# Closing stage of the second layer for both batches: PSUM banks paired into two-bank tensors, pooling split into probability and carry halves, carry residuals moved to GpSimd, and the tail reordered across engines

A Trainium2 kernel in raw Bass, reviewed for correctness before it was run.

## The reference

~~~python
import numpy as np
import jax
import jax.numpy as jnp
def _softmax(x, axis=-1):
    return jax.nn.softmax(x, axis=axis)
def _gelu(x):
    return jax.nn.gelu(x, approximate=True)
def _silu(x):
    return jax.nn.silu(x)
def _sigmoid(x):
    return jax.nn.sigmoid(x)
def _layernorm(x, axis=-1, eps=1e-05):
    m = jnp.mean(x, axis=axis, keepdims=True)
    v = jnp.var(x, axis=axis, keepdims=True)
    return (x - m) / jnp.sqrt(v + eps)
def _scatter_add(tgt, idx, src, axis=0):
    return tgt.at[idx].add(src)
def _segment_sum(src, seg, n):
    return jax.ops.segment_sum(src, seg, n)
kernel_name = 'mk_cond_resid_d2_seqx_r4_969e3c'
def setup_inputs(seed: int=0):
    np.random.seed(seed)
    _w = jnp.asarray
    def _rec_inputs():
        import jax
        import jax.numpy as jnp
        _rk = jax.random.key(seed)
        x = -0.0005207 + 1.001 * jax.random.normal(jax.random.fold_in(_rk, 1), (2, 1024, 256), jnp.float32)
        _lenS = 1024 - jax.random.randint(jax.random.fold_in(_rk, 7), (2,), 0, max(1, 1024 // 4) + 1, jnp.int32)
        _lenS2 = 1024 - jax.random.randint(jax.random.fold_in(_rk, 8), (2,), 0, max(1, 1024 // 4) + 1, jnp.int32)
        fside_Bx8_0 = jax.random.uniform(jax.random.fold_in(_rk, 11), (2, 8), jnp.float32, 0.0, 0.556406)
        condB_sharedgateprob = jax.random.uniform(jax.random.fold_in(_rk, 12), (2,), jnp.float32, 0.0, 0.794948)
        itok_B_0_2 = jax.random.randint(jax.random.fold_in(_rk, 13), (2,), 0, 3, jnp.int32)
        return (x, fside_Bx8_0, condB_sharedgateprob, itok_B_0_2)
    x, fside_Bx8_0, condB_sharedgateprob, itok_B_0_2 = _rec_inputs()
    def _L0_cond_setup():
        import jax, jax.numpy as jnp
        import numpy as np
        E, B, S, D, F = (8, 2, 256, 256, 1024)
        key = jax.random.key(seed)
        ks = jax.random.split(key, 9)
        sc_d = 1.0 / np.sqrt(D)
        sc_f = 1.0 / np.sqrt(F)
        hidden_states = jax.random.normal(ks[0], (B, S, D), dtype=jnp.float32)
        gating_probs = jax.nn.softmax(jax.random.normal(ks[1], (B, E), dtype=jnp.float32), axis=-1)
        shared_gate_prob = jax.nn.sigmoid(jax.random.normal(ks[2], (B, 1), dtype=jnp.float32))
        Wg = jax.random.normal(ks[3], (E, D, F), dtype=jnp.float32) * sc_d
        Wu = jax.random.normal(ks[4], (E, D, F), dtype=jnp.float32) * sc_d
        Wd = jax.random.normal(ks[5], (E, F, D), dtype=jnp.float32) * sc_f
        Sg = jax.random.normal(ks[6], (D, F), dtype=jnp.float32) * sc_d
        Su = jax.random.normal(ks[7], (D, F), dtype=jnp.float32) * sc_d
        Sd = jax.random.normal(ks[8], (F, D), dtype=jnp.float32) * sc_f
        return {'hidden_states': hidden_states, 'gating_probs': gating_probs, 'shared_gate_prob': shared_gate_prob, 'Wg': Wg, 'Wu': Wu, 'Wd': Wd, 'Sg': Sg, 'Su': Su, 'Sd': Sd}
    _L0_cond_all = _L0_cond_setup()
    _L0_cond_in = {k: v for k, v in _L0_cond_all.items() if k in ('Wg', 'Wu', 'Wd', 'Sg', 'Su', 'Sd')}
    del _L0_cond_all
    def _L1_cond_setup():
        import jax, jax.numpy as jnp
        import numpy as np
        NEG_INF = -1e+30
        key = jax.random.key(seed)
        k1, k2, k3, k4, k5 = jax.random.split(key, 5)
        B, S, D, A = (16, 256, 256, 64)
        hidden = jax.random.normal(k1, (B, S, D), dtype=jnp.float32)
        W1 = jax.random.normal(k2, (D, A), dtype=jnp.float32) / np.sqrt(D)
        b1 = jax.random.normal(k3, (A,), dtype=jnp.float32) * 0.01
        v = jax.random.normal(k4, (A,), dtype=jnp.float32) / np.sqrt(A)
        prompt_type_ids = jax.random.randint(k5, (B,), 0, 3, dtype=jnp.int32)
        return {'hidden': hidden, 'W1': W1, 'b1': b1, 'v': v, 'prompt_type_ids': prompt_type_ids}
    _L1_cond_all = _L1_cond_setup()
    _L1_cond_in = {k: v for k, v in _L1_cond_all.items() if k in ('W1', 'b1', 'v')}
    del _L1_cond_all
    return {'x': x, 'fside_Bx8_0': fside_Bx8_0, 'condB_sharedgateprob': condB_sharedgateprob, 'itok_B_0_2': itok_B_0_2, 'L0_cond_Wg': _L0_cond_in['Wg'], 'L0_cond_Wu': _L0_cond_in['Wu'], 'L0_cond_Wd': _L0_cond_in['Wd'], 'L0_cond_Sg': _L0_cond_in['Sg'], 'L0_cond_Su': _L0_cond_in['Su'], 'L0_cond_Sd': _L0_cond_in['Sd'], 'L1_cond_W1': _L1_cond_in['W1'], 'L1_cond_b1': _L1_cond_in['b1'], 'L1_cond_v': _L1_cond_in['v']}
def reference(x, fside_Bx8_0, condB_sharedgateprob, itok_B_0_2, L0_cond_Wg, L0_cond_Wu, L0_cond_Wd, L0_cond_Sg, L0_cond_Su, L0_cond_Sd, L1_cond_W1, L1_cond_b1, L1_cond_v):
    import jax
    import jax.numpy as jnp
    def _L0_cond_ref(hidden_states, gating_probs, shared_gate_prob, Wg, Wu, Wd, Sg, Su, Sd):
        import jax, jax.numpy as jnp
        import numpy as np
        E, B, S, D, F = (8, 2, 256, 256, 1024)
        h = hidden_states
        g = jnp.einsum('bsd,edf->ebsf', h, Wg)
        u = jnp.einsum('bsd,edf->ebsf', h, Wu)
        expert_outs = jnp.einsum('ebsf,efd->ebsd', jax.nn.silu(g) * u, Wd)
        expert_output = jnp.einsum('be,ebsd->bsd', gating_probs, expert_outs)
        shared = jnp.einsum('bsf,fd->bsd', jax.nn.silu(h @ Sg) * (h @ Su), Sd)
        sg = shared_gate_prob[:, :, None]
        return (1.0 - sg) * expert_output + sg * shared
    def _L1_cond_ref(hidden, W1, b1, v, prompt_type_ids):
        import jax, jax.numpy as jnp
        import numpy as np
        NEG_INF = -1e+30
        B, S, D = hidden.shape
        attn_in = jnp.tanh(jnp.einsum('bsd,da->bsa', hidden, W1) + b1)
        scores = jnp.einsum('bsa,a->bs', attn_in, v)
        idx = jnp.arange(S)
        j = idx[:, None]
        l = idx[None, :]
        prefix_m = l <= j
        postfix_m = l >= j
        cloze_m = l != j
        pt = prompt_type_ids[:, None, None]
        mask = jnp.where(pt == 0, prefix_m[None], jnp.where(pt == 1, postfix_m[None], cloze_m[None]))
        masked_scores = jnp.where(mask, scores[:, None, :], NEG_INF)
        p = jax.nn.softmax(masked_scores, axis=-1)
        cnt = jnp.sum(mask, axis=-1).astype(hidden.dtype)
        pooled = jnp.einsum('bjl,bld->bjd', p, hidden) / cnt[..., None]
        return pooled
    x = x + _L0_cond_ref(x, fside_Bx8_0, condB_sharedgateprob[:, None], L0_cond_Wg, L0_cond_Wu, L0_cond_Wd, L0_cond_Sg, L0_cond_Su, L0_cond_Sd)
    x = x + _L1_cond_ref(x, L1_cond_W1, L1_cond_b1, L1_cond_v, itok_B_0_2)
    return x
_drawn_inputs = setup_inputs
def setup_inputs(seed=0):
    import zlib
    import numpy as np
    out = dict(_drawn_inputs(seed))
    spreads = {}
    factors = {'L1_cond_W1': 19.605, 'L1_cond_b1': 64.0, 'L1_cond_v': 38.561}
    for name, (base, spread) in spreads.items():
        noise = np.random.default_rng([zlib.crc32(name.encode()), seed]).standard_normal(out[name].shape)
        drawn = base * np.exp(spread * noise) if base else spread * noise
        out[name] = jnp.asarray(drawn.astype(out[name].dtype))
    for name, factor in factors.items():
        out[name] = (out[name] * factor).astype(out[name].dtype)
    return out
~~~

## The kernel before

This version passed the check below.

Parts that the change does not touch are left out, as marked.

~~~python
from contextlib import ExitStack
from math import prod
import concourse.bass as bass
from concourse import mybir
F32 = mybir.dt.float32
F32R = mybir.dt.float32r
I32 = mybir.dt.int32
ALU = mybir.AluOpType
ACT = mybir.ActivationFunctionType
AX_X = mybir.AxisListType.X
P = 128
BANK = 512
NEG_INF = -1e30
XQ = {1: 0, 2: 1, 7: 2, 6: 3, 4: 4, 5: 5, 3: 6}
WQ = {1: 0, 2: 1, 3: 2, 5: 3, 7: 4, 6: 5, 4: 6}
NP = 7
def cond_resid_kernel(nc, x, fside, shared_gate, prompt_type, Wg, Wu, Wd, Sg, Su, Sd, W1, b1, v, out):
    B, S, D = x.shape
    E, _, F = Wg.shape
    A = W1.shape[1]
    KD = D // P
    NT = S // BANK
    NJ = S // P
    NEXP = E + 1
    FT = F // P
    CHUNK = 4
    FIRST = 8
    LAST = 12
    PAIR = 2
    LAG = 2
    HB = LAG + 1
    RING = 6
    RAWS = 2
    JB = BANK // D
    NB = NJ // JB
    PIECE = 2
    XA = D + 2
    LANES = (0, 32, 64)
    LANE = 32
# ... lines 40 to 52 left out
    NU, NG = len(uses), len(groups)
# ... lines 54 to 67 left out
    out_dram = out.rearrange("b (h j p) d -> b h p j d", p=P, j=PIECE)
    with ExitStack() as ctx:
        base = (nc.sbuf_base + 511) // 512 * 512
        cursor = [base]
        def place(name, shape, dt, offset):
            return nc.alloc_sbuf_tensor_at(name, shape, dt, offset=offset)
        def sb(name, shape, dt=F32):
            offset = cursor[0]
            cursor[0] += (prod(shape[1:]) * 4 + 31) // 32 * 32
            return place(name, shape, dt, offset)
        def bank(name):
            return ctx.enter_context(nc.psum_tensor(name, [P, BANK], F32))
        def sem(name):
            return ctx.enter_context(nc.semaphore(name))
        xT = sb("xT", [P, B, KD, S])
        l1_at = []
        xs_hi, xs_lo = [], []
        for b in range(B):
            l1_at.append(cursor[0])
            xs_hi.append(sb(f"xs_hi{b}", [P, NP, BANK], F32R))
            xs_lo.append(sb(f"xs_lo{b}", [P, NP, BANK], F32R))
            cursor[0] = l1_at[b] + 5 * S * 4 + (NJ * XA * 4 + 511) // 512 * 512 + S * 4
        s_tmp = [place(f"s_tmp{n}", [P, BANK], F32, l1_at[n // 2] + (2 * NP + n % 2) * BANK * 4) for n in range(4)]
        raw = sb("raw", [P, RAWS, 8, PAIR * P])
        raw_d = sb("raw_d", [P, RAWS, PAIR, D])
# ... lines 93 to 175 left out
            attnT.append(place(f"attnT{b}", [P, BANK], F32, at))
            at += BANK * 4
            carry.append(place(f"carry{b}", [P, S], F32, at))
            at += S * 4
            for name, where in (("row", row), ("row_self", row_self), ("row_before", row_before),
                                ("row_after", row_after), ("neg", neg)):
                where.append(place(f"{name}{b}", [P, P], F32, at))
                at += P * 4
            neg_r.append(place(f"neg_r{b}", [2 * LANE, P], F32R, at))
            at += P * 4
            x1.append(place(f"x1_{b}", [P, NJ, XA], F32, at))
            assert at + NJ * XA * 4 <= l1_at[b] + 5 * S * 4 + (NJ * XA * 4 + 511) // 512 * 512 + S * 4
        acc = [[bank(f"acc{d}{t}") for t in range(NT)] for d in range(KD)]
        g_ps = bank("g_ps")
        e_ps = bank("e_ps")
        v_ps = [bank(f"v_ps{i}") for i in range(2)]
        x_loaded = [[sem(f"x_loaded{b}{i}") for i in range(NJ // PIECE)] for b in range(B)]
        gates_loaded = sem("gates_loaded")
        l1_loaded = sem("l1_loaded")
        ones_ready = sem("ones_ready")
        blank_ready = sem("blank_ready")
        warm_done = sem("warm_done")
        ident_ready = sem("ident_ready")
        const_step = sem("const_step")
        gate_step = sem("gate_step")
        xT_done = sem("xT_done")
        xT_copied = sem("xT_copied")
        xT_own = sem("xT_own")
# ... lines 204 to 259 left out
        stored = sem("stored")
        DVE_L1 = {}
        def dve_steps(b, *names):
            for name in names:
                DVE_L1[name, b] = len(DVE_L1) + 1
        HEAD = 2
        BLOCKS = ("blkmax", "diag", "before", "after")
        JOINS = ("bias", "max1", "max2")
        CARRIED = ("carg", "earg", "cmax")
        EDIAG = tuple(f"ediag{at}" for at in LANES)
        MAXIMA = ("neg", "negr", "negl", "neg0", "neg1")
        dve_steps(0, *BLOCKS, *JOINS, *CARRIED, *MAXIMA, "parg0", "parg1", *EDIAG)
        dve_steps(1, *BLOCKS, *JOINS, *CARRIED, *MAXIMA, *EDIAG, "parg0", "parg1")
        dve_steps(0, *(f"{n}{j}" for j in range(NJ) for n in ("den", "rden")))
        dve_steps(1, *(f"{n}{j}" for j in range(NJ) for n in ("den", "rden")))
        L1_AT = end_of_b[0] + LAG + 1
        X1 = [[e_ps, g_ps, g_ps, e_ps], [g_ps, e_ps, g_ps, e_ps]]
        COL = e_ps[:, 0:NJ]
        ROW = [ps[:, 0:P] for ps in (g_ps, acc[0][NT - 1])]
        BLK = [ps[:, 0:NJ] for ps in (e_ps, acc[1][NT - 1])]
        MAXB = [[e_ps, e_ps], [acc[d][NT - 1] for d in range(KD)]]
        SUM = [ps[:, 0:XA] for ps in (v_ps[0], g_ps)]
        POOLED = [v_ps[1], *(acc[d][0] for d in range(KD)), v_ps[0]]
        def weights(n):
            hi, lo = (wq_hi, wq_lo) if n % RING < RING // 2 else (wq_hi2, wq_lo2)
            return hi[:, n % RING % (RING // 2)], lo[:, n % RING % (RING // 2)]
        CONST_STEPS = 2 * NT + 2 + 4 + 2 + 1 + 3 + 1 + 1 + 1 + 1 + 6 + 3 + 3 + B * (2 + 4 + 6 + 3)
        SQ = {5: 0, 7: 1, 6: 2, 3: 3}
        BLOCK = {1: (0, 0), 2: (0, 1), 4: (1, 1)}
        ROUNDED = ((1, 2, 4, 7, 6, 5, 3), (1, 2, 7, 6, 4, 5, 3))
        COPIED = (1, 4, 2)
        def sum_of(b, q):
            if b == 0:
                return {7: acc[0][1], 5: v_ps[1], 6: acc[0][0], 3: acc[1][0]}[q][:]
            return s_tmp[SQ[q]][:]
# ... lines 295 to 301 left out
        block = ctx.enter_context(nc.Block())
        def load_w(queue, m, w, tiles, rows, sem):
            e, f = uses[m * PAIR]
            n = len(tiles)
# ... lines 306 to 317 left out
        def load_x(queue, b, i):
            queue.dma_start(x_nat[:, b, i * PIECE:(i + 1) * PIECE, :], x_dram[b, i]).then_inc(x_loaded[b][i], 16)
        @block.sync
        def _(sp):
# ... lines 322 to 345 left out
            for b in range(B):
                for i in range(NJ // PIECE):
                    sp.wait_ge(out_done, b * NJ + (i + 1) * PIECE)
                    sp.dma_start(out_dram[b, i], x_nat[:, b, i * PIECE:(i + 1) * PIECE, :]).then_inc(stored, 16)
            sp.wait_ge(stored, 16 * B * NJ // PIECE)
        @block.gpsimd
        def _(pool):
            steps = [0]
            t_steps = [0]
            def const(ins):
                steps[0] += 1
                ins.then_inc(const_step, 1)
                pool.wait_ge(const_step, steps[0])
            def t_made(ins):
                t_steps[0] += 1
                ins.then_inc(t_step, 1)
                pool.wait_ge(t_step, t_steps[0])
            nc.gpsimd.memset(zero[:], 0.0).then_inc(ones_ready, 1)
            nc.gpsimd.memset(ones[:], 1.0).then_inc(ones_ready, 1)
            pool.wait_ge(ones_ready, 2)
            nc.gpsimd.affine_select(out=ident[:], in_=ones[:], compare_op=ALU.is_equal, fill=0.0, base=0,
                                    pattern=[[1, P]], channel_multiplier=-1).then_inc(ident_ready, 1)
            def split(src, hi, lo, n, hi_done, hi_count, lo_done):
                nc.gpsimd.tensor_tensor(hi, src, zero[:, 0:1].unsqueeze(2).broadcast_to([P, n, P]),
                                        ALU.add).then_inc(hi_done, 1)
                pool.wait_ge(hi_done, hi_count)
                nc.gpsimd.tensor_tensor(lo, src, hi.bitcast(F32), ALU.subtract).then_inc(lo_done, 1)
# ... lines 373 to 379 left out
            def split_d(n):
# ... lines 381 to 385 left out
                nc.gpsimd.tensor_tensor(wd_hi[:, n % RING, :], raw_d[:, s, j, :], zero[:, 0:1].broadcast_to([P, D]),
                                        ALU.add).then_inc(d_hi_done, 1)
                pool.wait_ge(d_hi_done, n + 1)
                nc.gpsimd.tensor_tensor(wd_lo[:, n % RING, :], raw_d[:, s, j, :], wd_hi[:, n % RING, :].bitcast(F32),
                                        ALU.subtract).then_inc(d_split, 1)
            def combine_pair(m):
                s = m % RAWS
                if m:
                    pool.wait_ge(staged_g[s], (m // RAWS + 1) * 16)
                    pool.wait_ge(staged_u[s], (m // RAWS + 1) * 16)
                    combine(s, slice(0, PAIR * P))
                    return
                hi, lo = weights(0)
                w = raw[:, s, :, 0:P]
                pool.wait_ge(first_g, 16)
                split(w[:, 1:3, :], hi[:, 0:2, :], lo[:, 0:2, :], 2, gu0_hi_done, 1, gu0_split)
                pool.wait_ge(first_u, 16)
                combine(s, slice(0, P))
                split(w[:, 3:8, :], hi[:, 2:NP, :], lo[:, 2:NP, :], NP - 2, gu_hi_done, 1, gu_split)
                pool.wait_ge(staged_g[s], 16)
                pool.wait_ge(staged_u[s], 16)
                combine(s, slice(P, PAIR * P))
            def constants():
# ... lines 409 to 429 left out
            def flags():
                pool.wait_ge(l1_loaded, (2 + 2 * NT) * 16)
                const(nc.gpsimd.tensor_copy(ptype[:], ptype_i[:]))
                const(nc.gpsimd.tensor_scalar(is_pre[:], ptype[:], 0.0, None, ALU.is_equal))
# ... lines 434 to 456 left out
            def make_gates():
                pool.wait_ge(gates_loaded, 2 * 16)
                nc.gpsimd.tensor_scalar(sg_rest[:], sg[:], -1.0, 1.0, ALU.mult, ALU.add).then_inc(gate_step, 1)
                nc.gpsimd.tensor_copy(gates[:, :, E:NEXP], sg[:].unsqueeze(2)).then_inc(gate_step, 1)
                pool.wait_ge(gate_step, 2)
                nc.gpsimd.tensor_tensor(gates[:, :, 0:E], probs[:], sg_rest[:].unsqueeze(2).broadcast_to([P, B, E]),
                                        ALU.mult).then_inc(gate_step, 1)
            EXTRA = {13: constants, 17: flags, 21: lambda: masks(0), 25: lambda: masks(1)}
            combine_pair(0)
            for n in range(NU):
                if n in EXTRA:
                    EXTRA[n]()
                if n % PAIR == 0 and n + PAIR < NU:
                    combine_pair(n // PAIR + 1)
                if n == 0:
                    make_gates()
                split_d(n)
            assert steps[0] == CONST_STEPS
            for b in range(B):
                pool.wait_ge(p_done[3], end_of_b[b] + 1)
                nc.gpsimd.memset(x1[b][:, :, D:XA], 1.0).then_inc(x1_ones, 1)
                nc.gpsimd.memset(e_diag[b][:], 0.0).then_inc(diag_zeroed, 1)
        @block.scalar
        def _(act):
            load_x(act, 0, 1)
            load_w(act, 0, Wg, (0,), slice(1, 3), first_g)
            load_w(act, 0, Wu, (0,), slice(0, 4, 3), first_u)
            act.wait_ge(ones_ready, 2)
            nc.scalar.activation(warm[:], zero[:], ACT.Silu).then_inc(warm_done, 1)
            def copy_xT(b, *blocks):
                for t, k in blocks:
                    act.wait_ge(xT_done, (b * NT + t) * KD + k + 1)
                    nc.scalar.activation(xT[:, b, k, t * BANK:(t + 1) * BANK], acc[k][t][:],
                                         ACT.Copy).then_inc(xT_copied, 1)
            def round_x(b, q):
                if q in SQ:
                    act.wait_ge(s_done[b], SQ[q] + 1)
                elif b == 0:
                    act.wait_ge(xT_done, BLOCK[q][0] * KD + BLOCK[q][1] + 1)
                nc.scalar.activation(xs_hi[b][:, XQ[q], :], x_source(b, q), ACT.Copy).then_inc(xs_hi_done[b], 1)
            def round_w(n):
# ... lines 498 to 500 left out
                elif n >= RING // 2:
                    act.wait_ge(xT_done, B * KD * NT)
                s, j = n // PAIR % RAWS, n % PAIR
                part = slice(2 if n == 1 else 0, NP)
                nc.scalar.activation(weights(n)[0][:, part, :], raw[:, s, 1 + part.start:8, j * P:(j + 1) * P],
                                     ACT.Copy).then_inc(gu_hi_done, 1)
            def seed(i):
# ... lines 508 to 510 left out
                elif i == 1:
                    act.wait_ge(xs_split[0], XQ[5] + 1)
                nc.scalar.activation(v_ps[i % 2][:], g_ps[:], ACT.Copy).then_inc(seeded, 1)
            def gate_first(i):
                act.wait_ge(p_done[2], i + 1)
                if i >= 2:
                    act.wait_ge(h_done[0], i - 1)
                nc.scalar.activation(silu0[:, i % 2, :], g_ps[:], ACT.Silu).then_inc(silu0_done, 1)
            def keep_p7(i):
                act.wait_ge(p_done[7], i + 1)
                if i:
                    act.wait_ge(up1_done, i)
                nc.scalar.activation(p7_sb[:], e_ps[:], ACT.Copy).then_inc(p7_copied, 1)
            def keep_v(i):
                act.wait_ge(p_done[6], i + 1)
                if i:
                    act.wait_ge(gate1_done, i)
                nc.scalar.activation(v_part[:], v_ps[i % 2][:], ACT.Copy).then_inc(v_copied, 1)
            def gate_second(i):
                act.wait_ge(gate1_done, i + 1)
# ... lines 531 to 538 left out
            def tanh(b):
                act.wait_ge(attn_done, b + 1)
                nc.scalar.activation(attnT[b][:], e_ps[:], ACT.Tanh, bias=b1_sb[:, 0:1]).then_inc(tanh_done, 1)
            def copy_col(b):
                act.wait_ge(col_done, b + 1)
                n = len(LANES)
                nc.scalar.activation(score_col[:, b, 0:n * LANE].rearrange("p (n j) -> p n j", j=LANE)[:, :, 0:NJ],
                                     COL.unsqueeze(1).broadcast_to([P, n, NJ]), ACT.Copy).then_inc(col_ready, 1)
            def copy_row(b):
                act.wait_ge(row_done, b + 1)
# ... lines 549 to 551 left out
            def copy_max(n):
                act.wait_ge(max_done, n + 1)
                nc.scalar.activation(carry[0][:, n * BANK:(n + 1) * BANK], MAXB[0][n][:],
                                     ACT.Copy).then_inc(max_copied, 1)
            def copy_x1(b, *banks):
                for n in banks:
                    act.wait_ge(x1_done, b * NB + n + 1)
                    nc.scalar.activation(x1[b][:, n * JB:(n + 1) * JB, 0:D],
                                         X1[b][n][:].rearrange("p (j d) -> p j d", d=D),
                                         ACT.Copy).then_inc(x1_copied, 1)
            def exp_blocks(b):
                act.wait_ge(dve_l1, DVE_L1["earg", b])
                nc.scalar.activation(e_blk[:, b, :], e_blk[:, b, :], ACT.Exp).then_inc(e_done, 1)
            def copy_sum(b):
                act.wait_ge(sum_done, b + 1)
                nc.scalar.activation(blk_sum[:, b, :], SUM[b], ACT.Copy).then_inc(sum_rounded, 1)
            def exp_carry(b, blocks):
                act.wait_ge(dve_l1, DVE_L1["bias", b])
                for j in blocks:
# ... lines 571 to 577 left out
                    nc.scalar.activation(carry[b][:, j * P:(j + 1) * P], src, ACT.Exp,
                                         bias=carry_bias[:, b, j:j + 1]).then_inc(carry_exp, 1)
            def round_carry(b, n):
                half = slice(n * BANK, (n + 1) * BANK)
                act.wait_ge(carry_exp, b * NJ + (n + 1) * BANK // P)
                act.wait_ge(max_done, (b + 1) * NT)
                nc.scalar.activation(carry_r[b][:, half], carry[b][:, half], ACT.Copy).then_inc(carry_rounded, 1)
            def exp_probs(b, blocks):
                act.wait_ge(col_ready, b + 1)
                for j in blocks:
                    act.wait_ge(dve_l1, DVE_L1[f"parg{j * P // BANK}", b])
# ... lines 589 to 643 left out
                if i < NT:
                    copy_xT(1, (i, 0), (i, 1))
                if i in round_at:
                    round_w(round_at[i])
                for q in ROUND_X1.get(i, ()):
                    round_x(1, q)
            exp_blocks(0)
            exp_carry(0, range(NJ))
            for n in range(NT):
                round_carry(0, n)
            exp_probs(0, range(NJ))
            tanh(1)
            copy_col(1)
            copy_row(1)
            copy_sum(0)
            copy_x1(1, 0, 1)
            exp_blocks(1)
            copy_x1(1, 2, 3)
            for n in range(NT):
                blocks = range(n * BANK // P, (n + 1) * BANK // P)
                exp_probs(1, blocks)
                if n:
                    copy_sum(1)
                exp_carry(1, blocks)
                round_carry(1, n)
        @block.vector
        def _(dve):
            nc.vector.memset(blank[:].bitcast(F32), 0.0).then_inc(blank_ready, 1)
            def half_of(b, t, k):
                return xT[:, b, k, t * BANK:(t + 1) * BANK]
            def combine_x(b, q):
                a11, a12, a21, a22 = (half_of(b, t, k) for t in range(NT) for k in range(KD))
                if b:
                    dve.wait_ge(xs_split[0], NP)
                dst = sum_of(b, q)
                if q == 5:
                    ins = nc.vector.scalar_tensor_tensor(out=dst, in0=a21 if b else acc[0][1][:], scalar=-1.0, in1=a22,
# ... lines 681 to 691 left out
            def rest_x(b, q):
# ... lines 693 to 695 left out
                nc.vector.tensor_tensor(xs_lo[b][:, XQ[q], :], x_source(b, q),
                                        xs_hi[b][:, XQ[q], :].bitcast(F32), ALU.subtract).then_inc(xs_split[b], 1)
            def rest_w(n):
                dve.wait_ge(gu_hi_done, n + 1)
# ... lines 700 to 702 left out
                nc.vector.tensor_tensor(lo[:, part, :], raw[:, s, 1 + part.start:8, j * P:(j + 1) * P],
                                        hi[:, part, :].bitcast(F32), ALU.subtract).then_inc(gu_split, 1)
            rest_x(0, 1)
            rest_x(0, 2)
            dve.wait_ge(xT_done, KD + 1)
            nc.vector.tensor_copy(half_of(0, 1, 0), acc[0][1][:]).then_inc(xT_own, 1)
            dve.wait_ge(xT_copied, COPIED.index(4) + 1)
            combine_x(0, 5)
# ... lines 711 to 720 left out
            nc.vector.tensor_tensor(weights(1)[1][:, 0:2, :], raw[:, 0, 1:3, P:PAIR * P],
                                    weights(1)[0][:, 0:2, :].bitcast(F32), ALU.subtract).then_inc(gu1_split, 1)
            rest_x(0, 5)
            rest_w(1)
# ... lines 725 to 732 left out
            def second_gate(i):
                dve.wait_ge(p_done[4], i + 1)
                dve.wait_ge(v_copied, i + 1)
                if i:
                    dve.wait_ge(silu1_done, i)
                nc.vector.tensor_tensor(gate1[:], e_ps[:], v_part[:], ALU.add).then_inc(gate1_done, 1)
            def second_up(i):
                dve.wait_ge(p_done[5], i + 1)
                dve.wait_ge(p7_copied, i + 1)
                nc.vector.tensor_tensor(up1[:], v_ps[i % 2][:], p7_sb[:], ALU.add).then_inc(up1_done, 1)
            def hidden_second(i):
                dve.wait_ge(silu1_done, i + 1)
# ... lines 745 to 747 left out
                nc.vector.scalar_tensor_tensor(out=h1[:], in0=silu1[:], scalar=gate_of(i), in1=up1[:],
                                               op0=ALU.mult, op1=ALU.mult).then_inc(h_done[1], 1)
            def hidden_first(i):
                dve.wait_ge(silu0_done, i + 1)
                dve.wait_ge(p_done[3], i + 1)
                nc.vector.scalar_tensor_tensor(out=v_ps[i % 2][:], in0=silu0[:, i % 2, :], scalar=gate_of(i),
                                               in1=v_ps[i % 2][:], op0=ALU.mult, op1=ALU.mult).then_inc(h_done[0], 1)
            def rest_h(t, i):
                dve.wait_ge(h_hi_done[t], i + 1)
                nc.vector.tensor_tensor(h_lo[t][:, i % HB, :], h_of(t, i), h_hi[t][:, i % HB, :].bitcast(F32),
                                        ALU.subtract).then_inc(h_split[t], 1)
            def add_acc(t, i):
                b = groups[i][0]
                half = slice(t * BANK, (t + 1) * BANK)
                dve.wait_ge(down_done[t], i + 1)
                for d in range(KD):
                    nc.vector.tensor_tensor(xT[:, b, d, half], acc[d][t][:], xT[:, b, d, half],
                                            ALU.add).then_inc(acc_read[t], 1)
            counted = [0]
            def step_done(name, b, ins):
                counted[0] += 1
                assert DVE_L1[name, b] == counted[0], (name, b)
# ... lines 770 to 823 left out
            def prob_args(b, n):
                dve.wait_ge(max_done, b * NT + n + 1)
                if b == 0:
                    dve.wait_ge(max_copied, n + 1)
                k = BANK // P
                step_done(f"parg{n}", b, nc.vector.tensor_tensor(
                    probT[b][:, n * k:(n + 1) * k, :], MAXB[b][n][:].rearrange("p (j q) -> p j q", q=P),
                    mask[:, b, :].unsqueeze(1).broadcast_to([P, k, P]), ALU.add))
            def block_weights(b):
                dve.wait_ge(e_done, b + 1)
                dve.wait_ge(diag_zeroed, b + 1)
                for at in LANES:
                    step_done(f"ediag{at}", b, nc.vector.tensor_tensor(
                        e_diag[b][:, :, at:at + NJ], e_blk[:, b, :].unsqueeze(2).broadcast_to([P, NJ, NJ]), eye[:],
                        ALU.mult))
            def rest_carry(b, n):
                half, rows = slice(n * BANK, (n + 1) * BANK), slice(LANES[2], LANES[2] + LANE)
                dve.wait_ge(carry_rounded, b * NT + n + 1)
                nc.vector.tensor_tensor(carry_r[b][rows, half], carry[b][rows, half],
                                        carry_r[b][rows, half].bitcast(F32), ALU.subtract).then_inc(carry_done, 1)
            def rest_sum(b):
                rows = slice(LANES[1], LANES[1] + LANE)
                dve.wait_ge(sum_rounded, b + 1)
                nc.vector.tensor_tensor(blk_sum[rows, b, :], SUM[b][rows, :], blk_sum[rows, b, :].bitcast(F32),
                                        ALU.subtract).then_inc(sum_copied, 1)
            def finish(b, blocks):
                for j in blocks:
                    ps = POOLED[j % len(POOLED)]
                    dve.wait_ge(pool_done, b * NJ + j + 1)
                    step_done(f"den{j}", b, nc.vector.tensor_tensor(den[:, b, j:j + 1], ps[:, D:D + 1],
                                                                    cnt[:, b, j:j + 1], ALU.mult))
                    after_step(f"den{j}", b)
                    step_done(f"rden{j}", b, nc.vector.reciprocal(rden[:, b, j:j + 1], den[:, b, j:j + 1]))
                    after_step(f"rden{j}", b)
                    nc.vector.scalar_tensor_tensor(out=x_nat[:, b, j, :], in0=ps[:, 0:D],
                                                   scalar=rden[:, b, j:j + 1], in1=x1[b][:, j, 0:D],
                                                   op0=ALU.mult, op1=ALU.add).then_inc(out_done, 1)
            def second_layer(k):
                if k == 1:
                    dve.wait_ge(const_step, CONST_STEPS)
                    block_maxima(0)
                elif k == 2:
                    max_joins(0)
                elif k == 3:
                    negative_maxima(0)
                elif k == 4:
                    for n in range(NT):
                        spread_out(0, n)
            def second_layer_bank(k):
# ... lines 873 to 876 left out
            for i in range(NG):
# ... lines 878 to 890 left out
                rest_h(1, i)
                rest_h(0, i)
                second_layer(i - L1_AT)
                if i == 2:
                    dve.wait_ge(xT_copied, len(BLOCK) + KD * NT)
                for q in COMBINE_X1.get(i, ()):
                    combine_x(1, q)
                for q in REST_X1.get(i, ()):
                    rest_x(1, q)
            block_weights(0)
            add_acc(0, NG - 1)
            add_acc(1, NG - 1)
            for n in range(NT):
                rest_carry(0, n)
            block_maxima(1)
            max_joins(1)
            carried_maxima(1)
            negative_maxima(1)
            for n in range(NT):
                spread_out(1, n)
            rest_sum(0)
            block_weights(1)
            for n in range(NT):
                prob_args(1, n)
            half = len(POOLED)
            finish(0, range(half))
            rest_carry(1, 0)
            finish(0, range(half, half + HEAD))
            rest_sum(1)
            rest_carry(1, 1)
            finish(0, range(half + HEAD, NJ))
            finish(1, range(NJ))
        @block.tensor
        def _(pe):
            def transpose_x(b, *halves):
                n = NJ // NT
                for t in halves:
                    for k in range(KD):
                        for j in range(n):
                            if k == 0 and j % PIECE == 0:
                                pe.wait_ge(x_loaded[b][(t * n + j) // PIECE], 16)
                            mm = nc.tensor.transpose(acc[k][t][:, j * P:(j + 1) * P],
                                                     x_nat[:, b, t * n + j, k * P:(k + 1) * P], ident[:])
                        mm.then_inc(xT_done, 1)
            def keep_busy(n, *banks):
                for k in range(n):
                    nc.tensor.matmul(banks[k % len(banks)][:], blank[:, 0:P], blank[:], start=True, stop=True)
            def three_pass(ps, w_hi, w_lo, a_hi, a_lo, start, stop):
                nc.tensor.matmul(ps, w_hi, a_hi, start=start, stop=False, skip_group_check=True)
                nc.tensor.matmul(ps, w_lo, a_hi, start=False, stop=False, skip_group_check=True)
                return nc.tensor.matmul(ps, w_hi, a_lo, start=False, stop=stop, skip_group_check=True)
            def product(q, i, ps, start):
                b, n = groups[i][:2]
                if i == first_of_b[b]:
# ... lines 945 to 983 left out
            def down(t, i):
# ... lines 985 to 987 left out
                if first and acc_before[i]:
                    pe.wait_ge(acc_read[t], KD * acc_before[i])
                elif first:
                    pe.wait_ge(xT_copied, len(BLOCK) + KD * NT)
                pe.wait_ge(h_split[t], i + 1)
                for d in range(KD):
# ... lines 994 to 997 left out
            def attn(b):
                for t in range(NT):
                    pe.wait_ge(acc_read[t], KD * acc_of_b[b])
                    for k in range(KD):
                        mm = nc.tensor.matmul(e_ps[:], W1_sb[:, k, (1 - t) * A:(1 - t) * A + P],
# ... lines 1003 to 1011 left out
            def score_rows(b):
                pe.wait_ge(col_ready, b + 1)
                nc.tensor.transpose(ROW[b], score_col[:, b, :], ident[:]).then_inc(row_done, 1)
            def spread_blocks(b):
                pe.wait_ge(dve_l1, DVE_L1["diag", b])
                nc.tensor.matmul(BLK[b], ones[0:NJ, :], blk_max_diag[:, b, :], start=True,
                                 stop=True).then_inc(blk_done, 1)
            def spread_maxima(b, n):
                pe.wait_ge(dve_l1, DVE_L1[f"neg{n}", b])
                nc.tensor.matmul(MAXB[b][n][:], ones[0:2 * LANE, :].bitcast(F32R),
                                 neg_max[b][:, n * BANK // P:(n + 1) * BANK // P, :],
                                 start=True, stop=True).then_inc(max_done, 1)
            def transpose_x1(b, *banks):
                for n in banks:
                    if n >= 2:
                        pe.wait_ge(x1_copied, b * NB + n - 1)
                    for j in range(JB):
                        for k in range(KD):
                            tok = (n * JB + j) * P
                            mm = nc.tensor.transpose(X1[b][n][:, j * D + k * P:j * D + (k + 1) * P],
                                                     xT[:, b, k, tok:tok + P], ident[:])
                    mm.then_inc(x1_done, 1)
            def block_sums(b, blocks):
                pe.wait_ge(dve_l1, DVE_L1[EDIAG[-1], b])
                pe.wait_ge(x1_copied, NB * (b + 1))
                pe.wait_ge(x1_ones, b + 1)
                for j in blocks:
                    mm = nc.tensor.matmul(SUM[b], e_diag[b][:, j, :], x1[b][:, j, 0:XA],
                                          start=j == 0, stop=j == NJ - 1, skip_group_check=True)
                if NJ - 1 in blocks:
                    mm.then_inc(sum_done, 1)
            def pooled(b, blocks):
                for j in blocks:
                    n = b * NJ + j
                    if n >= len(POOLED):
                        pe.wait_ge(out_done, n - len(POOLED) + 1)
                    elif j == len(POOLED) - 1:
                        pe.wait_ge(sum_copied, 1)
                    pe.wait_ge(prob_done, n + 1)
                    nc.tensor.matmul(POOLED[j % len(POOLED)][:, 0:XA], probT[b][:, j, :], x1[b][:, j, 0:XA],
                                     start=True, stop=False, skip_group_check=True)
                pe.wait_ge(sum_copied, b + 1)
                for j in blocks:
                    pe.wait_ge(carry_done, b * NT + j * P // BANK + 1)
                    nc.tensor.matmul(POOLED[j % len(POOLED)][:, 0:XA], carry_r[b][:, j * P:(j + 1) * P],
                                     blk_sum[:, b, :], start=False, stop=True, skip_group_check=True).then_inc(pool_done, 1)
            bank_users = {L1_AT: ((tanh_done, 1), None),
                          L1_AT + 1: ((col_ready, 1), (row_copied, 2)),
                          L1_AT + 2: ((x1_copied, 1), (x1_copied, 2)),
                          L1_AT + 3: ((dve_l1, DVE_L1["earg", 0]), (x1_copied, 3)),
                          L1_AT + 4: ((x1_copied, 4), None),
                          L1_AT + 5: ((dve_l1, DVE_L1["parg0", 0]), None),
                          L1_AT + 6: ((dve_l1, DVE_L1["parg1", 0]), None)}
            def first_bank(k):
                if k in range(7):
                    pe.wait_ge(gate1_done, L1_AT + k + 1)
                if k == 0:
# ... lines 1069 to 1116 left out
                if i + 1 < NG:
                    p7(i + 1)
                    p6(i + 1)
                second_bank(i - L1_AT)
                if i >= LAG:
                    down(1, i - LAG)
            for t in range(NT):
                down(t, NG - LAG)
            for t in range(NT):
                down(t, NG - 1)
            attn(1)
            pe.wait_ge(h_split[0], NG)
            block_sums(0, range(2))
            score_cols(1)
            block_sums(0, range(2, 3))
            score_rows(1)
            block_sums(0, range(3, 5))
            spread_blocks(1)
            block_sums(0, range(5, NJ))
            transpose_x1(1, 0, 1)
            pe.wait_ge(row_copied, 2 * B)
            spread_maxima(1, 0)
            pe.wait_ge(dve_l1, DVE_L1["earg", 1])
            spread_maxima(1, 1)
            transpose_x1(1, 2, 3)
            for j in range(0, len(POOLED), HEAD):
                pooled(0, range(j, j + HEAD))
            block_sums(1, range(NJ))
            for j in range(len(POOLED), NJ, HEAD):
                pooled(0, range(j, j + HEAD))
            for j in range(0, NJ, HEAD):
                pooled(1, range(j, j + HEAD))
_INS = ["x", "fside_Bx8_0", "condB_sharedgateprob", "itok_B_0_2", "L0_cond_Wg", "L0_cond_Wu", "L0_cond_Wd",
        "L0_cond_Sg", "L0_cond_Su", "L0_cond_Sd", "L1_cond_W1", "L1_cond_b1", "L1_cond_v"]
def kernel(**inputs):
    import numpy as np
    import concourse.bacc as bacc
    from concourse.bass_utils import run_bass_kernel_spmd
    nc = bacc.Bacc("TRN2", target_bir_lowering=False, num_devices=1)
    arrays, args = {}, []
    for name in _INS:
        a = np.ascontiguousarray(inputs[name])
        arrays[f"in_{name}"] = a
        args.append(nc.dram_tensor(f"in_{name}", a.shape, mybir.dt.from_np(a.dtype), kind="ExternalInput").ap())
    args.append(nc.dram_tensor("out_x", inputs["x"].shape, F32, kind="ExternalOutput").ap())
# ... lines 1162 to 1164 left out
~~~

## The change

The change shortens the tail after the last expert group. Pooled blocks are finished two at a time: each pair lives in one two-bank PSUM tensor, so the denominator and its reciprocal take one VectorE instruction per pair. Carry residuals move to the idle GpSimd queue. Batch 1's transposes start earlier in banks that are already free, and the probability matmuls are issued ahead of the carry matmuls so that TensorE fills its waits.

~~~diff
--- before.py
+++ after.py
@@ -76,8 +76,10 @@
             cursor[0] += (prod(shape[1:]) * 4 + 31) // 32 * 32
             return place(name, shape, dt, offset)
         def bank(name):
             return ctx.enter_context(nc.psum_tensor(name, [P, BANK], F32))
+        def banks(name, n):
+            return ctx.enter_context(nc.psum_tensor(name, [P, n, BANK], F32))
         def sem(name):
             return ctx.enter_context(nc.semaphore(name))
         xT = sb("xT", [P, B, KD, S])
         l1_at = []
@@ -184,12 +186,14 @@
             neg_r.append(place(f"neg_r{b}", [2 * LANE, P], F32R, at))
             at += P * 4
             x1.append(place(f"x1_{b}", [P, NJ, XA], F32, at))
             assert at + NJ * XA * 4 <= l1_at[b] + 5 * S * 4 + (NJ * XA * 4 + 511) // 512 * 512 + S * 4
-        acc = [[bank(f"acc{d}{t}") for t in range(NT)] for d in range(KD)]
+        acc_of = [banks(f"acc_of{t}", KD) for t in range(NT)]
+        acc = [[acc_of[t][:, d, :] for t in range(NT)] for d in range(KD)]
         g_ps = bank("g_ps")
         e_ps = bank("e_ps")
-        v_ps = [bank(f"v_ps{i}") for i in range(2)]
+        v_both = banks("v_both", 2)
+        v_ps = [v_both[:, i, :] for i in range(2)]
         x_loaded = [[sem(f"x_loaded{b}{i}") for i in range(NJ // PIECE)] for b in range(B)]
         gates_loaded = sem("gates_loaded")
         l1_loaded = sem("l1_loaded")
         ones_ready = sem("ones_ready")
@@ -268,19 +272,20 @@
         CARRIED = ("carg", "earg", "cmax")
         EDIAG = tuple(f"ediag{at}" for at in LANES)
         MAXIMA = ("neg", "negr", "negl", "neg0", "neg1")
         dve_steps(0, *BLOCKS, *JOINS, *CARRIED, *MAXIMA, "parg0", "parg1", *EDIAG)
-        dve_steps(1, *BLOCKS, *JOINS, *CARRIED, *MAXIMA, *EDIAG, "parg0", "parg1")
-        dve_steps(0, *(f"{n}{j}" for j in range(NJ) for n in ("den", "rden")))
-        dve_steps(1, *(f"{n}{j}" for j in range(NJ) for n in ("den", "rden")))
+        dve_steps(1, *BLOCKS, *JOINS, *CARRIED, *MAXIMA, "parg0", "parg1", *EDIAG)
+        dve_steps(0, *(f"{n}{j}" for j in range(0, NJ, HEAD) for n in ("den", "rden")))
+        dve_steps(1, *(f"{n}{j}" for j in range(0, NJ, HEAD) for n in ("den", "rden")))
         L1_AT = end_of_b[0] + LAG + 1
-        X1 = [[e_ps, g_ps, g_ps, e_ps], [g_ps, e_ps, g_ps, e_ps]]
+        X1 = [[e_ps, g_ps, g_ps, e_ps], [g_ps, v_ps[1], g_ps, e_ps]]
         COL = e_ps[:, 0:NJ]
         ROW = [ps[:, 0:P] for ps in (g_ps, acc[0][NT - 1])]
         BLK = [ps[:, 0:NJ] for ps in (e_ps, acc[1][NT - 1])]
         MAXB = [[e_ps, e_ps], [acc[d][NT - 1] for d in range(KD)]]
         SUM = [ps[:, 0:XA] for ps in (v_ps[0], g_ps)]
-        POOLED = [v_ps[1], *(acc[d][0] for d in range(KD)), v_ps[0]]
+        POOLED_PAIR = [acc_of[0], v_both]
+        POOLED = [acc[0][0], acc[1][0], *v_ps]
         def weights(n):
             hi, lo = (wq_hi, wq_lo) if n % RING < RING // 2 else (wq_hi2, wq_lo2)
             return hi[:, n % RING % (RING // 2)], lo[:, n % RING % (RING // 2)]
         CONST_STEPS = 2 * NT + 2 + 4 + 2 + 1 + 3 + 1 + 1 + 1 + 1 + 6 + 3 + 3 + B * (2 + 4 + 6 + 3)
@@ -471,12 +476,20 @@
                 if n == 0:
                     make_gates()
                 split_d(n)
             assert steps[0] == CONST_STEPS
+            def rest_carry(b, n):
+                half, rows = slice(n * BANK, (n + 1) * BANK), slice(LANES[2], LANES[2] + LANE)
+                pool.wait_ge(carry_rounded, b * NT + n + 1)
+                nc.gpsimd.tensor_tensor(carry_r[b][rows, half], carry[b][rows, half],
+                                        carry_r[b][rows, half].bitcast(F32), ALU.subtract).then_inc(carry_done, 1)
             for b in range(B):
                 pool.wait_ge(p_done[3], end_of_b[b] + 1)
                 nc.gpsimd.memset(x1[b][:, :, D:XA], 1.0).then_inc(x1_ones, 1)
                 nc.gpsimd.memset(e_diag[b][:], 0.0).then_inc(diag_zeroed, 1)
+            for b in range(B):
+                for n in range(NT):
+                    rest_carry(b, n)
         @block.scalar
         def _(act):
             load_x(act, 0, 1)
             load_w(act, 0, Wg, (0,), slice(1, 3), first_g)
@@ -652,21 +665,23 @@
             for n in range(NT):
                 round_carry(0, n)
             exp_probs(0, range(NJ))
             tanh(1)
+            copy_x1(1, 0)
             copy_col(1)
             copy_row(1)
+            copy_x1(1, 1)
+            exp_blocks(1)
             copy_sum(0)
-            copy_x1(1, 0, 1)
-            exp_blocks(1)
             copy_x1(1, 2, 3)
-            for n in range(NT):
-                blocks = range(n * BANK // P, (n + 1) * BANK // P)
+            halves = [range(n * BANK // P, (n + 1) * BANK // P) for n in range(NT)]
+            for blocks in halves:
                 exp_probs(1, blocks)
-                if n:
-                    copy_sum(1)
-                exp_carry(1, blocks)
-                round_carry(1, n)
+            exp_carry(1, halves[0])
+            round_carry(1, 0)
+            copy_sum(1)
+            exp_carry(1, halves[1])
+            round_carry(1, 1)
         @block.vector
         def _(dve):
             nc.vector.memset(blank[:].bitcast(F32), 0.0).then_inc(blank_ready, 1)
             def half_of(b, t, k):
@@ -835,30 +850,27 @@
                 for at in LANES:
                     step_done(f"ediag{at}", b, nc.vector.tensor_tensor(
                         e_diag[b][:, :, at:at + NJ], e_blk[:, b, :].unsqueeze(2).broadcast_to([P, NJ, NJ]), eye[:],
                         ALU.mult))
-            def rest_carry(b, n):
-                half, rows = slice(n * BANK, (n + 1) * BANK), slice(LANES[2], LANES[2] + LANE)
-                dve.wait_ge(carry_rounded, b * NT + n + 1)
-                nc.vector.tensor_tensor(carry_r[b][rows, half], carry[b][rows, half],
-                                        carry_r[b][rows, half].bitcast(F32), ALU.subtract).then_inc(carry_done, 1)
             def rest_sum(b):
                 rows = slice(LANES[1], LANES[1] + LANE)
                 dve.wait_ge(sum_rounded, b + 1)
                 nc.vector.tensor_tensor(blk_sum[rows, b, :], SUM[b][rows, :], blk_sum[rows, b, :].bitcast(F32),
                                         ALU.subtract).then_inc(sum_copied, 1)
             def finish(b, blocks):
-                for j in blocks:
-                    ps = POOLED[j % len(POOLED)]
-                    dve.wait_ge(pool_done, b * NJ + j + 1)
-                    step_done(f"den{j}", b, nc.vector.tensor_tensor(den[:, b, j:j + 1], ps[:, D:D + 1],
-                                                                    cnt[:, b, j:j + 1], ALU.mult))
+                for j in blocks[::HEAD]:
+                    n, two = b * NJ + j, slice(j, j + HEAD)
+                    pair = POOLED_PAIR[n // HEAD % len(POOLED_PAIR)]
+                    dve.wait_ge(pool_done, n + HEAD)
+                    step_done(f"den{j}", b, nc.vector.tensor_tensor(den[:, b, two], pair[:, :, D], cnt[:, b, two],
+                                                                    ALU.mult))
                     after_step(f"den{j}", b)
-                    step_done(f"rden{j}", b, nc.vector.reciprocal(rden[:, b, j:j + 1], den[:, b, j:j + 1]))
+                    step_done(f"rden{j}", b, nc.vector.reciprocal(rden[:, b, two], den[:, b, two]))
                     after_step(f"rden{j}", b)
-                    nc.vector.scalar_tensor_tensor(out=x_nat[:, b, j, :], in0=ps[:, 0:D],
-                                                   scalar=rden[:, b, j:j + 1], in1=x1[b][:, j, 0:D],
-                                                   op0=ALU.mult, op1=ALU.add).then_inc(out_done, 1)
+                    for i in range(HEAD):
+                        nc.vector.scalar_tensor_tensor(out=x_nat[:, b, j + i, :], in0=pair[:, i, 0:D],
+                                                       scalar=rden[:, b, j + i:j + i + 1], in1=x1[b][:, j + i, 0:D],
+                                                       op0=ALU.mult, op1=ALU.add).then_inc(out_done, 1)
             def second_layer(k):
                 if k == 1:
                     dve.wait_ge(const_step, CONST_STEPS)
                     block_maxima(0)
@@ -899,27 +911,21 @@
                     rest_x(1, q)
             block_weights(0)
             add_acc(0, NG - 1)
             add_acc(1, NG - 1)
-            for n in range(NT):
-                rest_carry(0, n)
             block_maxima(1)
             max_joins(1)
             carried_maxima(1)
             negative_maxima(1)
             for n in range(NT):
                 spread_out(1, n)
             rest_sum(0)
-            block_weights(1)
             for n in range(NT):
                 prob_args(1, n)
-            half = len(POOLED)
-            finish(0, range(half))
-            rest_carry(1, 0)
-            finish(0, range(half, half + HEAD))
+            block_weights(1)
+            finish(0, range(6))
             rest_sum(1)
-            rest_carry(1, 1)
-            finish(0, range(half + HEAD, NJ))
+            finish(0, range(6, NJ))
             finish(1, range(NJ))
         @block.tensor
         def _(pe):
             def transpose_x(b, *halves):
@@ -1022,10 +1028,14 @@
                                  neg_max[b][:, n * BANK // P:(n + 1) * BANK // P, :],
                                  start=True, stop=True).then_inc(max_done, 1)
             def transpose_x1(b, *banks):
                 for n in banks:
-                    if n >= 2:
-                        pe.wait_ge(x1_copied, b * NB + n - 1)
+                    if b == 0 and n >= 2:
+                        pe.wait_ge(x1_copied, n - 1)
+                    elif n == 2:
+                        pe.wait_ge(x1_copied, NB + 1)
+                    elif n == 3:
+                        pe.wait_ge(col_ready, B)
                     for j in range(JB):
                         for k in range(KD):
                             tok = (n * JB + j) * P
                             mm = nc.tensor.transpose(X1[b][n][:, j * D + k * P:j * D + (k + 1) * P],
@@ -1039,22 +1049,28 @@
                     mm = nc.tensor.matmul(SUM[b], e_diag[b][:, j, :], x1[b][:, j, 0:XA],
                                           start=j == 0, stop=j == NJ - 1, skip_group_check=True)
                 if NJ - 1 in blocks:
                     mm.then_inc(sum_done, 1)
-            def pooled(b, blocks):
+            def pool_probs(b, blocks):
                 for j in blocks:
                     n = b * NJ + j
-                    if n >= len(POOLED):
+                    if n == 2:
+                        pe.wait_ge(sum_copied, 1)
+                    elif n == 3:
+                        pe.wait_ge(x1_copied, NB + 2)
+                    elif n >= len(POOLED):
                         pe.wait_ge(out_done, n - len(POOLED) + 1)
-                    elif j == len(POOLED) - 1:
-                        pe.wait_ge(sum_copied, 1)
+                    pe.wait_ge(x1_copied, b * NB + j * P * NB // S + 1)
+                    pe.wait_ge(x1_ones, b + 1)
                     pe.wait_ge(prob_done, n + 1)
-                    nc.tensor.matmul(POOLED[j % len(POOLED)][:, 0:XA], probT[b][:, j, :], x1[b][:, j, 0:XA],
+                    nc.tensor.matmul(POOLED[n % len(POOLED)][:, 0:XA], probT[b][:, j, :], x1[b][:, j, 0:XA],
                                      start=True, stop=False, skip_group_check=True)
+            def pool_carries(b, blocks):
                 pe.wait_ge(sum_copied, b + 1)
                 for j in blocks:
+                    n = b * NJ + j
                     pe.wait_ge(carry_done, b * NT + j * P // BANK + 1)
-                    nc.tensor.matmul(POOLED[j % len(POOLED)][:, 0:XA], carry_r[b][:, j * P:(j + 1) * P],
+                    nc.tensor.matmul(POOLED[n % len(POOLED)][:, 0:XA], carry_r[b][:, j * P:(j + 1) * P],
                                      blk_sum[:, b, :], start=False, stop=True, skip_group_check=True).then_inc(pool_done, 1)
             bank_users = {L1_AT: ((tanh_done, 1), None),
                           L1_AT + 1: ((col_ready, 1), (row_copied, 2)),
                           L1_AT + 2: ((x1_copied, 1), (x1_copied, 2)),
@@ -1125,28 +1141,33 @@
             for t in range(NT):
                 down(t, NG - 1)
             attn(1)
             pe.wait_ge(h_split[0], NG)
-            block_sums(0, range(2))
+            transpose_x1(1, 0, 1)
             score_cols(1)
-            block_sums(0, range(2, 3))
+            block_sums(0, range(1))
             score_rows(1)
-            block_sums(0, range(3, 5))
+            block_sums(0, range(1, 4))
             spread_blocks(1)
-            block_sums(0, range(5, NJ))
-            transpose_x1(1, 0, 1)
+            block_sums(0, range(4, NJ))
+            transpose_x1(1, 2, 3)
+            pool_probs(0, range(1))
             pe.wait_ge(row_copied, 2 * B)
             spread_maxima(1, 0)
+            pool_probs(0, range(1, 2))
             pe.wait_ge(dve_l1, DVE_L1["earg", 1])
             spread_maxima(1, 1)
-            transpose_x1(1, 2, 3)
-            for j in range(0, len(POOLED), HEAD):
-                pooled(0, range(j, j + HEAD))
-            block_sums(1, range(NJ))
-            for j in range(len(POOLED), NJ, HEAD):
-                pooled(0, range(j, j + HEAD))
+            pool_carries(0, range(2))
+            pool_probs(0, range(2, 4))
+            pool_carries(0, range(2, 4))
+            for j in range(4, NJ, HEAD):
+                pool_probs(0, range(j, j + HEAD))
+                pool_carries(0, range(j, j + HEAD))
+                if j == 4:
+                    block_sums(1, range(NJ))
             for j in range(0, NJ, HEAD):
-                pooled(1, range(j, j + HEAD))
+                pool_probs(1, range(j, j + HEAD))
+                pool_carries(1, range(j, j + HEAD))
 _INS = ["x", "fside_Bx8_0", "condB_sharedgateprob", "itok_B_0_2", "L0_cond_Wg", "L0_cond_Wu", "L0_cond_Wd",
         "L0_cond_Sg", "L0_cond_Su", "L0_cond_Sd", "L1_cond_W1", "L1_cond_b1", "L1_cond_v"]
 def kernel(**inputs):
     import numpy as np
~~~

## The check

The check is the build for the chip, then a run in the instruction-level simulator with its race detector on. The run must end, and the outputs must be finite and agree with the reference within bounds. The ways it can end:

A. it passes
B. a data race: two accesses to the same memory (SBUF, PSUM or DRAM) that nothing orders, a PSUM bank conflict among them
C. a semaphore race: a wait that different increments can meet, or an increment or clear that is not ordered with a wait and can change what the wait sees
D. deadlock or hang: instructions wait on each other for ever, whether the build finds the cycle, the simulator stops, or the run times out
E. NaN or inf turns up in an output or on the way
F. wrong values: finite, but they differ from the reference by more than the check allows
G. a read of memory that was never written or still holds another tile's data, or an access out of bounds
H. the build refuses the kernel: no space, an operand or instruction that the hardware rules do not allow, or a check of the builder such as low-precision accumulation
I. the chip stops the program with an error

## The review, before the run

**PSUM layout.** The allocation is 2+2+1+1+2 = 8 banks. `acc[d][t]` and `v_ps[i]` become single-bank slices of `acc_of[t]` and `v_both`. They are used with `[:]`, column slices and `rearrange`, and the code already slices the slices that `weights()` returns. `POOLED[n % 4]` is acc00, acc10, v0, v1. `POOLED_PAIR[n // HEAD % 2]` is `acc_of[0]`, `v_both`. The two agree for n = 0..15.

**First use of each bank in the tail.**
- g_ps and v_ps[1] (`transpose_x1(1, 0, 1)`): `pe.wait_ge(h_split[0], NG)` comes after the last `rest_h(0)`. That follows `hidden_first` (hence `silu0_done`), `keep_v`, `second_up` and the rounding of h. Both banks are free.
- xT for batch 1: `attn(1)` waits on `acc_read[t]` for both halves.
- g_ps again (n=2): `x1_copied` ≥ NB+1 = 5, so bank 0's copy has ended. ScalarE now runs `copy_x1(1, 0)` right after `tanh(1)`.
- e_ps (n=3): `col_ready` ≥ 2, after tanh and the column copy.
- acc[0][0] and acc[1][0]: covered by `acc_read`.
- v_ps[0] (n=2 pooled): `sum_copied` ≥ 1, after ScalarE's and VectorE's reads of `SUM[0]`.
- v_ps[1] (n=3 pooled): `x1_copied` ≥ 6.
- g_ps as `SUM[1]`: `block_sums(1)` waits for `x1_copied` ≥ 8.
- `MAXB[1]`: row_copied ≥ 4 and earg guard the two writes. ScalarE's `exp_carry(1, …)` now follows both `exp_probs(1, …)`, which wait for parg0 and parg1. ScalarE and VectorE therefore do not read one bank together.

**Reuse of pooled banks.** For n ≥ 4, TensorE waits for `out_done` ≥ n−3. Block 4 overwrites acc00 after block 0's final read, while VectorE may still read acc10, which is another bank. The paired denominator read is earlier in VectorE order than either `out_done`.

**Split accumulation.** `pool_probs` opens with start=True and `pool_carries` adds with start=False. Between them come, for pair 0, `spread_maxima(1, …)` into acc[*][1] and, for each pair, its other pooled bank. By the Trainium skill's PSUM page, a start clears flags only in its own bank, so the partial sums survive.

**Counts.** `pool_done` grows in block order, and `finish` waits for n+2 = 2, 4, …, 16. The new `dve_steps` order (parg before EDIAG for b=1, den/rden at even j) matches the VectorE calls: `finish(0, range(6))` gives 0, 2, 4, then 6, then batch 1. `x1_copied` uses j//2, which is the right transposed bank.

**carry_done.** Only GpSimd raises it now, in order (0,0), (0,1), (1,0), (1,1). Each residual waits for its own `carry_rounded`. Partitions 64..95 are rewritten in place before TensorE reads that half. GpSimd writing F32R from a bitcast subtraction is already used in `split`, and the operands are SBUF.

**Deadlock.** GpSimd's waits in the memset loop just before `rest_carry` are on `p_done[3]` only. VectorE's j=4 finish needs `pool_carries(0, 4..5)`, which TensorE issues before `block_sums(1)`. VectorE already did `block_weights(1)` before `finish`, so `block_sums(1)` can run. Then `copy_sum(1)` and `rest_sum(1)` follow. ScalarE reaches `copy_sum(1)` after `round_carry(1, 0)`, which needs only earlier work. TensorE needs `sum_copied` ≥ 2 only in `pool_carries(1)`. No cycle appears.

**Shapes.** `pair[:, :, D]`, `den[:, b, two]` and `cnt[:, b, two]` are all [P, 2]. Column 256 is written by the XA = 258 wide matmul. Only one input is in PSUM, and the arithmetic is unchanged.

**Least trusted.** The move of `rest_carry(0, …)` off VectorE removes an implicit order before batch 1's VectorE work. It would matter only if a batch 1 buffer shared bytes with `carry[0]` or `carry_r[0]`. The visible buffers are placed per batch at `l1_at[b]`, so this looks safe, though some placements are not shown. Next is whether the builder accepts two-bank PSUM tensors.

A 0.87, B 0.05, C 0.01, D 0.02, E 0.005, F 0.015, G 0.01, H 0.015, I 0.005

Forecast: A

## The result

The version failed with a data race.

~~~text
RaceCondition: Serialization hazard (Pool instruction with Q7 core 4 reading SBUF partitions 64-79 then Pool instruction with Q7 core 0 reading SBUF partitions 64-79): the earlier instruction is Pool instruction #360 and engine Pool is only synchronized with Pool instructions through #359 when the current instruction issues; two Q7 cores both reading, or both writing, the same 16 SBUF partitions at the same time can corrupt data and hang the Pool engine (seen on trn2 hardware). Make the Pool engine wait for the earlier instruction's completion before it issues the current one.
Earlier instruction:
I-1215 :  PL TensorTensor wait:S[d_hi_done]>=80 out=[dt.float32r@wd_lo_61_set+256:[[1536, 128], [1, 256]]] in=[dt.float32@raw_d_59_set+768:[[1024, 128], [1, 256]], dt.float32@wd_hi_60_set+256:[[1536, 128], [1, 256]]] op=AluOpType.subtract  update:S[d_split]++1
Current instruction:
I-1223 :  PL TensorTensor wait:S[carry_rounded]>=1 out=[dt.float32r@carry_r0_133_set+65536:[[1024, 32], [1, 512]]] in=[dt.float32@carry0_136_set+65536:[[1024, 32], [1, 512]], dt.float32@carry_r0_133_set+65536:[[1024, 32], [1, 512]]] op=AluOpType.subtract  update:S[carry_done]++1
~~~

## The repair

A later version passed the same check. Against the failing version:

~~~diff
--- before.py
+++ after.py
@@ -480,20 +480,25 @@
             def rest_carry(b, n):
                 half, rows = slice(n * BANK, (n + 1) * BANK), slice(LANES[2], LANES[2] + LANE)
                 pool.wait_ge(carry_rounded, b * NT + n + 1)
                 nc.gpsimd.tensor_tensor(carry_r[b][rows, half], carry[b][rows, half],
                                         carry_r[b][rows, half].bitcast(F32), ALU.subtract).then_inc(carry_done, 1)
             for b in range(B):
                 pool.wait_ge(p_done[3], end_of_b[b] + 1)
                 nc.gpsimd.memset(x1[b][:, :, D:XA], 1.0).then_inc(x1_ones, 1)
                 nc.gpsimd.memset(e_diag[b][:], 0.0).then_inc(diag_zeroed, 1)
+            pool.wait_ge(d_split, NU)
+            pool.wait_ge(x1_ones, B)
+            pool.wait_ge(diag_zeroed, B)
             for b in range(B):
                 for n in range(NT):
+                    if b * NT + n:
+                        pool.wait_ge(carry_done, b * NT + n)
                     rest_carry(b, n)
         @block.scalar
         def _(act):
             load_x(act, 0, 1)
             load_w(act, 0, Wg, (0,), slice(1, 3), first_g)
             load_w(act, 0, Wu, (0,), slice(0, 4, 3), first_u)
             act.wait_ge(ones_ready, 2)
             nc.scalar.activation(warm[:], zero[:], ACT.Silu).then_inc(warm_done, 1)
             def copy_xT(b, *blocks):
~~~

## Why

**The fault.** The change moves `rest_carry` from VectorE to GpSimd. It becomes the first GpSimd instruction in the printed code that does not start at partition 0. Its rows are `slice(LANES[2], LANES[2] + LANE)`, which is partitions 64 to 95. The tool shows the same: offset 65536 over a row of 1024 elements is partition 64, with 32 partitions.

The other GpSimd instructions whose shapes are printed, those of `split_d` among them, cover all 128 partitions from 0. There core k always meets the partitions that core k handled before. The message gives a different assignment for the new instruction: Q7 core 0 reads partitions 64-79, where the 128-partition instruction used core 4. The first sixteen rows of an instruction therefore seem to go to core 0 wherever it starts.

**Order of events.** The earlier instruction waits for `d_hi_done` >= 80, so it is the `lo` subtract of `split_d(79)`. Slot 79 % 6 = 1 fits the offset 256 in `wd_lo`, and offset 768 in `raw_d` is s = 1, j = 1. That subtract raises `d_split`, but no printed line of the GpSimd queue waits for `d_split`.

The queue's last wait on its own work in `split_d` is `pool.wait_ge(d_hi_done, n + 1)`. That covers the `hi` half, which fits "only synchronized with Pool instructions through #359". A later trip would have waited for 81, so trip 79 appears to be the last.

Then come two `pool.wait_ge(p_done[3], end_of_b[b] + 1)` waits and four memsets that nothing on the queue waits for. Then `rest_carry(0, 0)` waits only for `carry_rounded` >= 1, which ScalarE raises. Nothing printed in ScalarE's `round_carry(0, 0)` depends on the last `wd_lo`. Core 4 may still be reading partitions 64-79 for #360 when core 0 reads them for `rest_carry`.

The two instructions name no tensor in common: `raw_d`, `wd_hi` and `wd_lo` against `carry0` and `carry_r0`. The clash is between two cores in one group of sixteen partitions, so no buffer-by-buffer check shows it. It is also not a matter of stale data.

**The repair.** `pool.wait_ge(d_split, NU)` removes the reported pair. All the `lo` subtracts, #360 included, have completed before `rest_carry` is issued.

`pool.wait_ge(x1_ones, B)` and `pool.wait_ge(diag_zeroed, B)` order the memsets. The `x1` memset writes all the partitions of its tile, and by the message's rule two cores writing the same sixteen partitions are refused too. `rest_carry` writes partitions 64 to 95 through other cores than a 128-partition memset would use. These waits follow from the rule, but no run shows that the check would fail without them.

The waits on `carry_done` between successive `rest_carry` calls order instructions with the same start and the same rows. By the assignment in the message each core meets its own partitions again. Whether these waits are needed is not settled (not run).

The repair is a cure. The waits are on completion increments, so the accesses really are ordered. They depend only on earlier work in the same queue, so they add no cycle.

**What stays open.** The tool stopped at its first finding. Whether the simulator's values would have been right, and whether the reordered PSUM banks alone were clean in the failing version, is shown only by the repaired version passing with those parts unchanged.

## On a chip

Yes, it could: the tool message says that two Q7 cores reading, or writing, the same 16 partitions at once can corrupt data and hang the Pool engine, and that this was seen on trn2 hardware. The Trainium skill's GPSIMD Engine Reference supports the missing order, since completion of one Pool instruction does not hold back the next. How often the last subtract would really still be in flight at that point is not shown.

## The review in hindsight

The review forecast A and gave B 0.05. The step that stopped short, true as far as it went, is "GpSimd writing F32R from a bitcast subtraction is already used in `split`, and the operands are SBUF." It compared opcode and dtype, but not the partition range. `split` covers 128 partitions from 0, while `rest_carry` covers rows 64 to 95.

The review also closed the semaphores with "Each residual waits for its own `carry_rounded`." That orders GpSimd against ScalarE. It says nothing about earlier work on the same queue, whose completion the review did not take up.

Its least trusted place was indeed the move of `rest_carry`, but for shared bytes and for the order lost on VectorE. The printed lines show the missing wait before any run: `split_d` ends in a subtract with `.then_inc(d_split, 1)` that no printed line of the GpSimd queue waits for, and the memsets that follow have no wait after them either. The version before had the same gap and passed; that it matters for rows 64 to 95 rests on the core assignment and the rule in the tool message. The code's own `const` and `t_made` helpers wait after each instruction, a hint that this queue does not order itself.

## What to carry to other kernels

When an instruction moves to GpSimd, compare its start partition and partition count with those of every earlier GpSimd instruction that has not been waited for. If the ranges overlap but start at different partitions, different Q7 cores can meet in the same sixteen partitions, even when the tensors share no byte. A wait on another engine's semaphore does not by itself order the GpSimd queue with itself: wait on the completion semaphores of those earlier GpSimd instructions, memsets included.
